# Conditioned token mixing, top-two mixture of experts with shared expert, adapter FFN

A Trainium2 kernel in raw Bass, and a series of changes to it. Each change is traced through the code, then its result is given.

Tokens are processed in 8 groups of 512. The tensor engine mixes each group in `condition(i)`, the scalar engine adds `bias` and stores `xtr`, and the tensor engine transposes it for the router and the shared expert. Routed experts then run over pairs of slot tiles, and a second feed-forward layer with adapters writes the output. Each engine runs its own instruction stream, and named semaphores order the streams; the experts' products are taken from high and low float32r parts in `three`. Many buffers share addresses: the early buffers lie inside `w13h`, and the PSUM banks pass from one stage to the next.

## The inputs

The reference program's inputs, by name, type and shape:

~~~text
x: float32 [128, 32, 256]
itok_B_0_7: int32 [128]
fside_8xS_0: float32 [8, 32]
itok_B_0_6: int32 [128]
L0_cond_weights: float32 [8, 32, 32]
L0_ffn_gate_w: float32 [8, 256]
L0_ffn_w1: float32 [8, 176, 256]
L0_ffn_w2: float32 [8, 256, 176]
L0_ffn_w3: float32 [8, 176, 256]
L0_ffn_sw1: float32 [352, 256]
L0_ffn_sw2: float32 [256, 352]
L0_ffn_sw3: float32 [352, 256]
L1_cond_W: float32 [256, 256]
L1_cond_A: float32 [8, 16, 256]
L1_cond_Bm: float32 [8, 256, 16]
L1_cond_scalings: float32 [8]
L1_ffn_w_gating: float32 [2, 256, 1024]
L1_ffn_w_linear: float32 [1024, 256]
~~~

## The kernel

This version passes the check below. Parts that the changes do not touch are left out, as marked.

~~~python
from contextlib import ExitStack
import numpy as np
import concourse.bass as bass
from concourse import mybir
F32 = mybir.dt.float32
F32R = mybir.dt.float32r
BF16 = mybir.dt.bfloat16
F16 = mybir.dt.float16
F8 = mybir.dt.float8e4
I32 = mybir.dt.int32
ALU = mybir.AluOpType
ACT = mybir.ActivationFunctionType
AX = mybir.AxisListType
P = 128
BATCH, CH, D = 128, 32, 256
TOK = BATCH * CH
TILES = TOK // P
GT = 4
GTOK = GT * P
GROUPS = TILES // GT
BPT = P // CH
E, INNER = 8, 176
SHARED = 2 * INNER
REST = INNER - P
LO_AT = 64
COLS = 32
HALF = GROUPS // 2
SC = 118
SCH = [(0, SC), (SC, SC), (2 * SC, SHARED - 2 * SC)]
KC = D // P
HID = 1024
HC = HID // P
SLOT_TILES = 2 * TILES + E
PAIRS = SLOT_TILES // 2
USED_TILES = 2 * TILES + E - 1
WORDS = SLOT_TILES // 8
W_STEPS = PAIRS // 2 - 2
WG_COLS = KC * 2 * HID // W_STEPS
WL_COLS = HC * D // W_STEPS
L1_PARTS = 4
WARM = 40
EARLY = GROUPS - 2
ENTRIES = 2 * TILES
FIRST_LANES = 36
POOL_WEIGHTS = 2
POOL_PLACES = 28
MASKED = -1e30
TROW = CH + 1
C_ID, C_LOW, C_BLK, _, C_ADAPTER, _, C_DESC, C_EXCL, C_J = 0, 128, 256, 260, 261, 262, 264, 272, 336
C_PACK = C_J + P
C_TOKEN = C_PACK + SLOT_TILES
C_COLS = C_TOKEN + TILES
MIDDLE = TOK // 2
FP8_MAX = 240.0
LAST = ((0, 2, 6), (2, 3, 7), (3, 4, 5))
def tiles_of(i):
    return min(2, USED_TILES - 2 * i)
def adaln_ffn(nc, front_in, adapters, consts, table, x, gate, sw13, sw2, rw13, rw2, l1w, scal, wgate, wlin, out, kept, slots_out):
    x_t = x.rearrange("(g j p) f -> g p j f", j=GT, p=P)
    out_t = out.rearrange("(g j p) f -> g p j f", j=GT, p=P)
    kept_t = kept.rearrange("(g j p) f -> g p j f", j=GT, p=P)
    slots_out_t = slots_out.rearrange("(t p) f -> p t f", p=P)
    ctx = ExitStack()
    with ctx:
        base = [(nc.sbuf_base + 63) // 64 * 64]
        def at(name, shape, dt, place=None):
            place = base if place is None else place
            size = int(np.prod(shape[1:])) * mybir.dt.size(dt)
            t = nc.alloc_sbuf_tensor_at(name, shape, dt, offset=place[0])
            place[0] += (size + 63) // 64 * 64
            return t
        def sem(name):
            return ctx.enter_context(nc.semaphore(name))
        def psum(name, shape, dt=F32):
            return ctx.enter_context(nc.psum_tensor(name, shape, dt))
        cst = at("cst", [P, C_COLS], F32)
        xres = at("xres", [P, TILES, D], F32)
        prob = at("prob", [P, 2, TILES], F32)
        slot = at("slot", [P, 2, TILES], I32)
        perm = at("perm", [P, SLOT_TILES], I32)
        amask = at("amask", [P, BATCH], F32)
        tword = at("tword", [1, WORDS], I32)
        early = [base[0]]
        tabr = at("tabr", [P, TROW, E], F32, early)
        hot = at("hot", [P, 2 * TILES, E], F32, early)
        wrow = at("wrow", [P, TILES, CH], F32, early)
        prod = at("prod", [P, GT, CH, E], F32, early)
        early[0] = base[0] + 4 * KC * SHARED * 4
        front = at("front", [P, 2 * TILES + E], I32, early)
        xtr_last = at("xtr_last", [P, GT, D], F32, early)
        bias_of = at("bias_of", [P, TILES, E], F32, early)
        bias = at("bias", [P, TILES], F32, early)
        gatew = at("gatew", [P, KC, E], F32, early)
        gate4 = at("gate4", [P, KC, HALF, COLS], F32, early)
        lraw = at("lraw", [P, 2, P], F32, early)
        scl = at("scl", [P, 1], F32, early)
        idi = at("idi", [P, BATCH], I32, early)
        w13h = at("w13h", [P, E, KC * SHARED], F32R)
        assert early[0] <= base[0], (early[0], base[0])
        w13l = at("w13l", [P, E, KC * SHARED], F32R)
        swst = at("swst", [P, KC * 2 * SHARED], F32, [base[0]])
        sw2st = at("sw2st", [P, 3 * D], F32, [base[0] + 8 * KC * SHARED])
        w2h = at("w2h", [P, E, 2 * D], F32R)
        w2l = at("w2l", [P, E, 2 * D], F32R)
        after_routed = base[0]
        w13raw = at("w13raw", [P, E, KC * SHARED], F32, [after_routed - 8 * 2 * D * E - 4 * KC * SHARED * E])
        w2raw = at("w2raw", [P, E, 2 * D], F32, [after_routed - 4 * 2 * D * E])
        xt_at = base[0]
        xtT = at("xtT", [P, GROUPS - 1, KC, GTOK], F32)
        pf = [xt_at]
        places = at("places", [P, ENTRIES, SLOT_TILES], F16, pf)
        lanes_rest = at("lanes_rest", [P, ENTRIES - FIRST_LANES, P], F16, pf)
        assert pf[0] <= xt_at + 16 * KC * GTOK, pf
        xtL = at("xtL", [P, GROUPS - 2, KC, GTOK], F32R, [xt_at])
        rings_at = base[0]
        hidden_at = rings_at + 4 * GT * D
        top_at = (nc.sbuf_usable_end - 8 * (KC * 2 * SHARED + 3 * D)) // 64 * 64
        top = [top_at]
        sw13h = at("sw13h", [P, KC, 2 * SHARED], F32R, top)
        sw13l = at("sw13l", [P, KC, 2 * SHARED], F32R, top)
        sw2h = at("sw2h", [SC, 3, D], F32R, top)
        sw2l = at("sw2l", [SC, 3, D], F32R, top)
        pr = [xt_at]
        l1st = at("l1st", [P, 4, D], F32, pr)
        wgst = at("wgst", [P, KC * 2 * HID], F32, pr)
        wlst = at("wlst", [P, HC * D], F32, pr)
        assert pr[0] == rings_at, (pr[0], rings_at)
        xg = at("xg", [P, 2, 2, D], F32, pr)
        xgh = at("xgh", [P, 2, 2 * KC * P], F32R, pr)
        xgl = at("xgl", [P, 2, 2 * KC * P], F32R, pr)
        silr = at("silr", [P, 2, INNER], F32, pr)
        hr = at("hr", [P, 3, P], F32, pr)
        hrh = at("hrh", [P, 2, 2, P], F32R, pr)
        hrl = at("hrl", [P, 2, P], F32R, pr)
        assert pr[0] <= rings_at + 40 * GTOK, (pr[0], rings_at)
        pr = [rings_at + 40 * GTOK]
        yr = at("yr", [P, 2, 2 * D], F32, pr)
        after_rings = pr[0]
        pc = [after_rings]
        l1h = at("l1h", [P, 4, D], F32R, pc)
        l1l = at("l1l", [P, 4, D], F32R, pc)
        wg8 = at("wg8", [P, KC, 2, HID], F8, pc)
        wl8 = at("wl8", [P, HC, D], F8, pc)
        px = [pc[0]]
        xtL_last = at("xtL_last", [P, KC, GTOK], F32R, [px[0]])
        xtT_last = at("xtT_last", [P, KC, GTOK], F32, px)
# ... lines 147 to 150 left out
        def xtr_of(g):
            return xtr[:, g] if g < GROUPS - 1 else xtr_last[:, :, :]
        def xT_of(g):
            return xtT[:, g] if g < GROUPS - 1 else xtT_last[:, :, :]
        def x_hi_of(i):
            return xsh[:, i % 2 if i <= EARLY else 0]
        def x_lo_of(i):
            return xtL[:, i] if i < EARLY else xsh[:, 1] if i == EARLY else xtL_last[:, :, :]
        def hidden(name, place):
            return (at("sil" + name, [SC, 2, GTOK], F32, place), at("hsf" + name, [SC, 2, GTOK], F32, place),
                    at("hsh" + name, [SC, 3, GTOK], F32R, place), at("hsl" + name, [SC, 3, GTOK], F32R, place))
# ... lines 162 to 208 left out
        xah = at("xah", [P, GTOK], F32R, q)
        xal = at("xal", [P, GTOK], F32R, q)
        h8 = at("h8", [P, 2, KC, GTOK], F8, q)
        gel = at("gel", [P, 2, GTOK], BF16, q)
        ff1 = at("ff1", [P, 2, GTOK], BF16, q)
        actb = at("actb", [P, 4, GTOK], BF16, q)
        act8 = at("act8", [P, HC, GTOK], F8, q)
        ob = at("ob", [P, GT, D], BF16, q)
        fin = at("fin", [P, 2, GT, D], F32, q)
        assert q[0] <= after_routed
        bank = [psum(f"bank{i}", [P, 512]) for i in range(8)]
        S = {}
        def s(name):
            if name not in S:
                S[name] = sem(name)
            return S[name]
        for name in ("ids_in front_in table_in const_in shapes_in gate_in sw_in hot_ready rows_ready c_link c_prep bias_made bias_ready "
                     "cond_done xt_ready T_done xtT_ready gate_spread raw_done raw_kept logit_psum "
                     "m_sub m_exp r_ob r_rank r_digits r_lanes r_places r_listed r_perm r_expert sw_hi sw_split "
                     "r_equal r_scaled xs_hi xs_split g_done u_done sil_ready h_ready hh_ready hs_split z_done z_added "
                     "rw_hi rw_split rw_split_pool "
                     "xr_T xr_hi xr_split up_done silr_ready hr_ready hr_T hr_hi hr_split y_done y_kept "
                     "l1_in l1_hi w_cast l1_ready y_stored "
                     "comb_a comb_done xm_T xm_hi xm_split xa_done xa_m xa_hi xa_split H_done h8_ready "
                     "gate_done up2_done gel_ready ff1_ready act_ready act8_ready down_done ob_ready fin_ready last_ready").split():
            s(name)
        x_first = [sem(f"x_first{h}") for h in range(2)]
        x_in = [sem(f"x_in{g}") for g in range(GROUPS)]
        rw_in = [sem(f"rw_in{e}") for e in range(E)]
        kept_early = sem("kept_early")
        kept_late = sem("kept_late")
        xg_in = [sem(f"xg_in{k}") for k in range(2)]
        y_out = [sem(f"y_out{k}") for k in range(2)]
        st_in = [sem(f"st_in{k}") for k in range(2)]
        first_in = [sem(f"first_in{j}") for j in range(GT)]
        yg_in = [sem(f"yg_in{k}") for k in range(2)]
        o_out = [sem(f"o_out{k}") for k in range(2)]
        ident = cst[:, C_ID:C_ID + P]
        def picks(t0, t1):
            shape = [P, t1 - t0, CH, E]
            return (tabr[:, 0:CH, :].unsqueeze(1).broadcast_to(shape),
                    hot[:, t0:t1, :].unsqueeze(2).broadcast_to(shape))
        block = ctx.enter_context(nc.Block())
        @block.sync
        def _(sp):
            sp.dma_start(tabr[:, :, :].rearrange("p j e -> p (j e)"), table).then_inc(s("table_in"), 16)
            sp.dma_start(xres[:, 0:2, :], x_t[0][:, 0:2, :]).then_inc(x_first[0], 16)
            def load_x(g):
                sp.dma_start(xres[:, g * GT:(g + 1) * GT, :], x_t[g]).then_inc(x_in[g], 16)
            def load_expert(e):
                for raw, src in ((w13raw, rw13), (w2raw, rw2)):
                    sp.dma_start(raw[:, e, :], src[:, e, :]).then_inc(rw_in[e], 16)
            def keep(g):
                sp.wait_ge(s("xt_ready"), g * GT + GT)
                sp.dma_start(kept_t[g], xtr_of(g)).then_inc(kept_early if g < GROUPS - 2 else kept_late, 16)
            for g in range(1, GROUPS):
                load_x(g)
            sp.dma_start(swst[:, :], sw13).then_inc(s("sw_in"), 16)
            sp.dma_start(sw2st[:, :], sw2).then_inc(s("sw_in"), 16)
            for g in range(GROUPS - 2):
                keep(g)
            for g in range(GROUPS - 2, GROUPS):
                load_expert(g - GROUPS + 2)
                keep(g)
            load_expert(2)
            load_expert(3)
            for e in range(4, E):
                sp.wait_ge(s("u_done"), e - 3)
                load_expert(e)
            sp.wait_ge(s("r_perm"), 1)
            sp.wait_ge(s("u_done"), EARLY * 3)
            sp.wait_ge(s("xs_split"), EARLY + 1)
            sp.dma_start(l1st[:, :, :], l1w).then_inc(s("l1_in"), 16)
            def load_step(p):
                if p >= 2:
                    sp.wait_ge(s("w_cast"), p - 1)
                for st, src, cols in ((wgst, wgate, WG_COLS), (wlst, wlin, WL_COLS)):
                    sp.dma_start(st[:, p * cols:(p + 1) * cols], src[:, p * cols:(p + 1) * cols]).then_inc(st_in[p % 2], 16)
            for i in range(PAIRS):
                if i % 2 == 0 and i // 2 < W_STEPS:
                    load_step(i // 2)
                sp.wait_ge(s("y_kept"), i + 1)
                n = tiles_of(i)
                sp.dma_start(slots_out_t[:, 2 * i:2 * i + n, :], yr[:, i % 2].rearrange("p (j f) -> p j f", j=2)[:, 0:n]).then_inc(y_out[i % 2], 16)
            for k in range(2):
                sp.wait_ge(y_out[k], 16 * PAIRS // 2)
            sp.sem_inc(s("y_stored"), 1)
            for g in range(GROUPS - 1):
                sp.wait_ge(s("fin_ready"), g * 2 + 2)
                sp.dma_start(out_t[g], fin[:, g % 2]).then_inc(o_out[g % 2], 16)
            for n, (j0, j1, _) in enumerate(LAST):
                sp.wait_ge(s("last_ready"), n + 1)
                sp.dma_start(out_t[GROUPS - 1][:, j0:j1, :], fin[:, 1, j0:j1, :]).then_inc(o_out[1], 16)
            sp.wait_ge(o_out[0], 16 * GROUPS // 2)
            sp.wait_ge(o_out[1], 16 * (GROUPS // 2 - 1 + len(LAST)))
        @block.gpsimd
        def _(pool):
            pool.memset(onesb[:, :], 1.0).then_inc(s("c_prep"), 1)
            pool.memset(segm[:, :, :], 1.0).then_inc(s("c_prep"), 1)
            pool.wait_ge(s("c_prep"), 2)
            pool.memset(segm[:, :, 0:1], 0.0).then_inc(s("c_prep"), 1)
            pool.wait_ge(s("hot_ready"), 1)
            pool.wait_ge(s("table_in"), 16)
            pool.tensor_tensor(bias_of[:, :, :], hot[:, TILES:, :], tabr[:, CH:TROW, :].broadcast_to([P, TILES, E]), ALU.mult
                               ).then_inc(s("bias_made"), 1)
            pool.memset(gate4[:, :, :, :], 0.0).then_inc(s("gate_spread"), 1)
            pool.wait_ge(s("gate_in"), 32)
            pool.wait_ge(s("gate_spread"), 1)
            for m in range(HALF):
                pool.tensor_copy(gate4[:, :, m, m * E:(m + 1) * E], gatew[:, :, :]).then_inc(s("gate_spread"), 1)
            pool.wait_ge(s("sw_in"), 32)
            for k in range(KC):
                pool.tensor_copy(sw13h[:, k, :], swst[:, k * 2 * SHARED:(k + 1) * 2 * SHARED]).then_inc(s("sw_hi"), 1)
            pool.wait_ge(s("xtT_ready"), 2)
            pool.tensor_copy(x_hi_of(0).rearrange("p a b -> p (a b)"), xT_of(0)[:, :, :].rearrange("p a b -> p (a b)")
                             ).then_inc(s("xs_hi"), 1)
            pool.tensor_copy(sw2h[:, :, :].rearrange("p a b -> p (a b)"), sw2st[0:SC, :]).then_inc(s("sw_hi"), 1)
            for e in range(POOL_WEIGHTS):
                pool.wait_ge(s("rw_hi"), e + 1)
# ... lines 328 to 348 left out
            def gather_tile(g, j):
                for k, buf in enumerate((ga, gb)):
                    pool.indirect_dma_start(out=buf[:, g % 2, j, :], out_offset=None, in_=slots_out,
                                            in_offset=bass.IndirectOffsetOnAxis(slot[:, k, g * GT + j:g * GT + j + 1], 0)
                                            ).then_inc(yg_in[g % 2] if g else first_in[j], 16)
            def gather(g):
                pool.wait_ge(s("comb_done"), (g - 1) * GT)
                for j in range(GT):
                    pool.wait_ge(s("gate_done"), (g - 2) * HC + 2 * j + 1)
                    gather_tile(g, j)
# ... lines 359 to 385 left out
        def _(act):
# ... lines 387 to 393 left out
            def conditioned(i):
                if i == 0:
                    act.wait_ge(s("bias_ready"), 1)
                for b in range(BPT):
                    act.wait_ge(s("cond_done"), i * BPT + b + 1)
                    act.activation(xtr_of(i)[:, b, :], bank[b][:, 0:D], ACT.Identity,
                                   bias=bias[:, i * GT + b:i * GT + b + 1]).then_inc(s("xt_ready"), 1)
            def shared_x_hi(i):
                act.wait_ge(s("xtT_ready"), i * 2 + 2)
# ... lines 403 to 407 left out
            def keep_xT(i):
                for c in range(KC):
                    act.wait_ge(s("T_done"), i * KC + c + 1)
                    act.activation(xT_of(i)[:, c, :], bank[6 + c][:, :], ACT.Copy).then_inc(s("xtT_ready"), 1)
            def keep_raw(h):
                act.wait_ge(s("raw_done"), h + 1)
                act.activation(lraw[:, h, :], bank[4][:, 0:P], ACT.Copy).then_inc(s("raw_kept"), 1)
# ... lines 415 to 435 left out
            def shared_act(i, buffers=hidden_s, chunks=range(3), between=()):
                for c in chunks:
                    shared_silu(i, c, buffers)
                    shared_h_hi(i, c, buffers)
                    if between:
                        token_places(*between[c])
            def routed_weight_hi(i):
                act.wait_ge(rw_in[i], 32)
                act.activation(w13h[:, i, :], w13raw[:, i, :], ACT.Copy)
                act.activation(w2h[:, i, :], w2raw[:, i, :], ACT.Copy).then_inc(s("rw_hi"), 1)
            act.wait_ge(s("sw_split"), KC + 1)
            act.wait_ge(s("xt_ready"), TILES)
            keep_raw(1)
            routed_weight_hi(0)
# ... lines 450 to 479 left out
            def routed_x_hi(i, k):
                act.wait_ge(s("xr_T"), i + 1)
                n = tiles_of(i) * KC * P
                act.activation(xgh[:, k, 0:n], bank[3 - k][:, 0:n], ACT.Copy).then_inc(s("xr_hi"), 1)
            def routed_silu(i):
                for j in range(tiles_of(i)):
                    act.wait_ge(s("up_done"), 2 * i + j + 1)
                    act.activation(silr[:, j, :], bank[j][:, 0:INNER], ACT.Silu).then_inc(s("silr_ready"), 1)
# ... lines 488 to 503 left out
            def routed(i, k, first=False):
                routed_h_hi(i - 1)
                routed_x_hi(i + 1, k)
                routed_silu(i)
                routed_y(i - 1, k, first)
            def second_hi(q):
                act.wait_ge(s("l1_in"), 16)
                act.activation(l1h[:, q, :], l1st[:, q, :], ACT.Copy).then_inc(s("l1_hi"), 1)
# ... lines 512 to 529 left out
            def xa_hi(g):
                act.wait_ge(s("xa_m"), g + 1)
                act.activation(xah[:, :], xaf[:, :], ACT.Copy).then_inc(s("xa_hi"), 1)
# ... lines 533 to 545 left out
                               ACT.Copy).then_inc(s("ob_ready"), 1)
            def last_out():
                g = GROUPS - 1
                act.wait_ge(s("fin_ready"), g * 2)
                for n, (j0, j1, b) in enumerate(LAST):
                    act.wait_ge(s("down_done"), g * 2 + n + 1)
                    act.activation(ob[:, j0:j1, :].rearrange("p a b -> p (a b)"),
                                   bank[b][:, 0:(j1 - j0) * D], ACT.Copy).then_inc(s("ob_ready"), 1)
            def ffn(g, first=False, last=False):
                for c in range(HC):
                    gelu(g, c, first)
                    if c == 5 and not last:
                        x_hi(g + 1)
                if last:
                    last_out()
                    return
                xa_hi(g + 1)
                down_out(g, 0, first)
                down_out(g, 1, first)
            x_hi(0, True)
            xa_hi(0)
            ffn(0, first=True)
            for g in range(1, GROUPS - 1):
                ffn(g)
            ffn(GROUPS - 1, last=True)
        @block.vector
        def _(dve):
            links = [0]
            def link(ins):
                links[0] += 1
                ins.then_inc(s("c_link"), 1)
                dve.wait_ge(s("c_link"), links[0])
            dve.wait_ge(s("front_in"), 16)
            dve.tensor_tensor(hot[:, :, :], front[:, 0:2 * TILES].unsqueeze(2).broadcast_to([P, 2 * TILES, E]),
                              front[:, 2 * TILES:].bitcast(F32).unsqueeze(1).broadcast_to([P, 2 * TILES, E]), ALU.is_equal
                              ).then_inc(s("hot_ready"), 1)
            selected = [0]
            def select_rows(t0, t1):
                link(dve.tensor_tensor(prod[:, 0:t1 - t0], *picks(t0, t1), ALU.mult))
                dve.tensor_reduce(wrow[:, t0:t1, :].rearrange("p t j -> p (t j)"),
                                  prod[:, 0:t1 - t0].rearrange("p t j e -> p (t j) e"), AX.X, ALU.add
                                  ).then_inc(s("rows_ready"), 1)
                selected[0] += 1
                dve.wait_ge(s("rows_ready"), selected[0])
            def shared_x_lo(i):
                dve.wait_ge(s("xs_hi"), i + 1)
                if i == EARLY:
                    dve.wait_ge(s("u_done"), EARLY * 3)
                elif i <= 1:
                    dve.wait_ge(s("raw_done"), 1)
                dve.tensor_tensor(x_lo_of(i).rearrange("p a b -> p (a b)"), xT_of(i)[:, :, :].rearrange("p a b -> p (a b)"),
                                  x_hi_of(i).bitcast(F32).rearrange("p a b -> p (a b)"), ALU.subtract).then_inc(s("xs_split"), 1)
            dve.wait_ge(s("table_in"), 16)
            dve.wait_ge(s("hot_ready"), 1)
            select_rows(0, GT)
            dve.wait_ge(s("bias_made"), 1)
            dve.tensor_reduce(bias[:, :], bias_of[:, :, :], AX.X, ALU.add).then_inc(s("bias_ready"), 1)
            select_rows(GT, 2 * GT)
            def shared_weight_lo(k):
                dve.wait_ge(s("sw_hi"), k + 1)
                if k < KC:
                    dve.tensor_tensor(sw13l[:, k, :], swst[:, k * 2 * SHARED:(k + 1) * 2 * SHARED],
                                      sw13h[:, k, :].bitcast(F32), ALU.subtract).then_inc(s("sw_split"), 1)
                else:
                    dve.tensor_tensor(sw2l[:, :, :].rearrange("p a b -> p (a b)"), sw2st[0:SC, :],
                                      sw2h[:, :, :].bitcast(F32).rearrange("p a b -> p (a b)"), ALU.subtract
                                      ).then_inc(s("sw_split"), 1)
            for i in range(2, GROUPS):
                select_rows(i * GT, (i + 1) * GT)
            dve.wait_ge(s("shapes_in"), 16)
            dve.wait_ge(s("const_in"), 16)
            dve.tensor_scalar(lowb[:, :], cst[:, C_LOW:C_LOW + P], -1.0, None, ALU.add)
            dve.tensor_copy(seq[:, :], cst[:, C_J:C_J + P])
            shared_weight_lo(0)
            shared_weight_lo(1)
            dve.wait_ge(s("gate_in"), 32)
            dve.wait_ge(s("ids_in"), 16)
            dve.tensor_scalar(amask[:, :], idi[:, :], cst[:, C_ADAPTER:C_ADAPTER + 1], scl[:, 0:1],
                              ALU.is_equal, ALU.mult)
            shared_weight_lo(2)
            shared_x_lo(0)
            shared_x_lo(1)
            def shared_mul(i, chunks=range(3), buffers=hidden_s):
                for c in chunks:
                    hidden_mul(i, c, buffers)
                    hidden_lo(i, c, buffers)
            def hidden_mul(i, c, buffers=hidden_s):
                sil, hsf, _, _ = buffers
                rows, b = SCH[c][1], c % 2
                dve.wait_ge(s("sil_ready"), i * 3 + c + 1)
                dve.wait_ge(s("u_done"), i * 3 + c + 1)
                if i or c == 2:
                    dve.wait_ge(s("hs_split"), i * 3 + c // 2)
                dve.tensor_tensor(hsf[0:rows, b, :], sil[0:rows, b, :], bank[2 + b][0:rows, :],
                                  ALU.mult).then_inc(s("h_ready"), 1)
            def hidden_lo(i, c, buffers=hidden_s):
                _, hsf, hsh, hsl = buffers
                rows, b = SCH[c][1], c % 2
                dve.wait_ge(s("hh_ready"), i * 3 + c + 1)
                dve.tensor_tensor(hsl[0:rows, c, :], hsf[0:rows, b, :], hsh[0:rows, c, :].bitcast(F32),
                                  ALU.subtract).then_inc(s("hs_split"), 1)
            def add_shared(i, halves=range(2)):
                for h in halves:
                    dve.wait_ge(s("z_done"), i * 2 + h + 1)
                    rows = xres[:, bass.ds(i * GT + 2 * h, 2), :].rearrange("p a b -> p (a b)")
                    dve.tensor_tensor(rows, rows, bank[6 + h][:, :], ALU.add).then_inc(s("z_added"), 1)
            def routed_weight_lo(i):
                dve.wait_ge(s("rw_hi"), i + 1)
                for raw, hi, lo in ((w13raw, w13h, w13l), (w2raw, w2h, w2l)):
                    ins = dve.tensor_tensor(lo[:, i, :], raw[:, i, :], hi[:, i, :].bitcast(F32), ALU.subtract)
                ins.then_inc(s("rw_split"), 1)
            def over_e(v):
                return v.unsqueeze(2).broadcast_to([P, TILES, E])
            desc = cst[:, C_DESC:C_DESC + E].unsqueeze(1).broadcast_to([P, TILES, E])
            def logit(h):
                return bank[5][:, h * P:(h + 1) * P].rearrange("p (j m e) -> p m j e", j=GT, m=HALF)
            def half(v, h):
                return v[:, h * TILES // 2:(h + 1) * TILES // 2]
# ... lines 664 to 672 left out
            def nearest(hot):
                link(dve.tensor_reduce(s1[:, :], r3[:, :, :], AX.X, ALU.max))
                link(dve.tensor_tensor(hot, r3[:, :, :], over_e(s1[:, :]), ALU.is_equal))
# ... lines 676 to 719 left out
            def one_hot_lanes(c0, c1):
                dst = lanes_first[:, c0:c1, :] if c1 <= FIRST_LANES else lanes_rest[:, c0 - FIRST_LANES:c1 - FIRST_LANES, :]
                dve.tensor_tensor(dst, seq[:, :].unsqueeze(1).broadcast_to([P, c1 - c0, P]),
                                  lanef[:, c0:c1].unsqueeze(2).broadcast_to([P, c1 - c0, P]), ALU.is_equal
                                  ).then_inc(s("r_lanes"), c1 - c0)
            def one_hot_places(c0, c1):
                dve.tensor_tensor(places[:, c0:c1, :], seq[:, 0:SLOT_TILES].unsqueeze(1).broadcast_to([P, c1 - c0, SLOT_TILES]),
                                  placeh[:, c0:c1].unsqueeze(2).broadcast_to([P, c1 - c0, SLOT_TILES]), ALU.is_equal
                                  ).then_inc(s("r_equal"), c1 - c0)
            def probability(k, hot):
                link(dve.tensor_tensor(r1[:, :, :], r3[:, :, :], hot, ALU.mult))
                link(dve.tensor_reduce(prob[:, k, :], r1[:, :, :], AX.X, ALU.max))
# ... lines 732 to 834 left out
            def second_lo(q):
                dve.wait_ge(s("l1_hi"), q + 1)
                dve.tensor_tensor(l1l[:, q, :], l1st[:, q, :], l1h[:, q, :].bitcast(F32), ALU.subtract
                                  ).then_inc(s("l1_ready"), 1)
# ... lines 839 to 852 left out
            def combine_a(g, k, j):
                dve.scalar_tensor_tensor(ga[:, k, j, :], ga[:, k, j, :], prob[:, 0, bass.ds(g * GT + j, 1)],
                                         xres[:, bass.ds(g * GT + j, 1), :].rearrange("p a b -> p (a b)"),
                                         ALU.mult, ALU.add).then_inc(s("comb_a"), 1)
            def combine_b(g, k, j):
                dve.wait_ge(s("comb_a"), g * GT + j + 1)
                dve.scalar_tensor_tensor(xm[:, k, j, :], gb[:, k, j, :], prob[:, 1, bass.ds(g * GT + j, 1)],
                                         ga[:, k, j, :], ALU.mult, ALU.add).then_inc(s("comb_done"), 1)
            def gathered(g, k):
                dve.wait_ge(yg_in[k], g * 64 + 64 * k)
# ... lines 863 to 867 left out
            def xa_mask(g):
                nb = GT * BPT
                dve.wait_ge(s("xa_done"), g + 1)
                dve.tensor_tensor(xaf[:, :].rearrange("p (b c) -> p b c", b=nb), bank[4][:, :].rearrange("p (b c) -> p b c", b=nb),
                                  amask[:, bass.ds(g * nb, nb)].unsqueeze(2).broadcast_to([P, nb, CH]),
                                  ALU.mult).then_inc(s("xa_m"), 1)
            def xa_lo(g):
                dve.wait_ge(s("xa_hi"), g + 1)
                dve.tensor_tensor(xal[:, :], xaf[:, :], xah[:, :].bitcast(F32), ALU.subtract).then_inc(s("xa_split"), 1)
# ... lines 877 to 896 left out
            def to_act8(c):
                dve.tensor_scalar(act8[:, c, :], actb[:, c % 4, :], FP8_MAX, -FP8_MAX, ALU.min, ALU.max,
                                  saturate=False).then_inc(s("act8_ready"), 1)
            def first_a(j):
                dve.wait_ge(first_in[j], 32)
                combine_a(0, 0, j)
# ... lines 903 to 952 left out
        def _(pe):
            def three(dst, ah, al, bh, bl, first, last):
                pe.matmul(dst, al, bh, start=first, stop=False, skip_group_check=True)
                pe.matmul(dst, ah, bl, start=False, stop=False, skip_group_check=True)
                return pe.matmul(dst, ah, bh, start=False, stop=last, skip_group_check=True)
            def condition(i):
                pe.wait_ge(s("rows_ready"), i + 1)
                for sem_in in x_first if i == 0 else [x_in[i]]:
                    pe.wait_ge(sem_in, 16)
                for b in range(BPT):
                    if i >= 1:
                        pe.wait_ge(s("xt_ready"), (i - 1) * BPT + b + 1)
                    rows = slice(b * CH, (b + 1) * CH)
                    for j in range(GT):
# ... lines 967 to 969 left out
            def transpose_xt(i):
                if i >= 1:
                    pe.wait_ge(s("xtT_ready"), i * 2)
                for b in range(BPT):
                    pe.wait_ge(s("xt_ready"), i * BPT + b + 1)
                    for c in range(KC):
                        ins = pe.transpose(bank[6 + c][:, :].rearrange("p (j b r) -> p b j r", j=GT, b=BPT)[:, b],
                                           xtr_of(i)[:, b, c * P:(c + 1) * P], ident)
                        if b == BPT - 1:
                            ins.then_inc(s("T_done"), 1)
            def router(i):
                h, m = i // HALF, i % HALF
                pe.wait_ge(s("xtT_ready"), i * 2 + 2)
                if m == 0 and h:
                    pe.wait_ge(s("raw_kept"), h)
                for c in range(KC):
                    for j in range(GT):
                        ins = pe.matmul(bank[4][j * COLS:(j + 1) * COLS, 0:P], gate4[:, c, m, :],
                                        xT_of(i)[:, c, j * P:(j + 1) * P], start=(m == 0 and c == 0),
                                        stop=(m == HALF - 1 and c == KC - 1), tile_position=(0, j * COLS), skip_group_check=True)
                if m == HALF - 1:
                    ins.then_inc(s("raw_done"), 1)
            def logits(h):
                pe.wait_ge(s("raw_kept"), h + 1)
                pe.transpose(bank[5][:, h * P:(h + 1) * P], lraw[:, h, :], ident).then_inc(s("logit_psum"), 1)
# ... lines 995 to 1001 left out
                transpose_xt(i)
                if i == 1:
                    pe.wait_ge(s("gate_spread"), 1 + HALF)
                if i >= 1:
                    router(i - 1)
                if i == HALF + 1:
                    logits(0)
            def ranks():
                pe.wait_ge(s("r_ob"), 1)
                pe.matmul(bank[4][:, 0:TILES * E], lowb[:, :], ohb[:, :, :].rearrange("p e t -> p (e t)"),
                          start=True, stop=False, skip_group_check=True)
                pe.wait_ge(s("c_prep"), 3)
                pe.matmul(bank[4][:, 0:TILES * E], onesb[:, :], upto[:, :, :].rearrange("p e t -> p (e t)"),
                          start=False, stop=False, skip_group_check=True)
                pe.matmul(bank[4][:, TILES * E:TILES * E + E], onesb[:, :], upto[:, :, TILES - 1:TILES].rearrange("p e t -> p (e t)"),
                          start=False, stop=True, skip_group_check=True).then_inc(s("r_rank"), 1)
            def listed(c0, c1):
                for c in range(c0, c1):
                    pe.wait_ge(s("r_lanes"), c + 1)
                    if c < POOL_PLACES:
                        pe.wait_ge(s("r_places"), c + 1)
                    else:
                        pe.wait_ge(s("r_scaled"), c - POOL_PLACES + 1)
                    lane = lanes_first[:, c, :] if c < FIRST_LANES else lanes_rest[:, c - FIRST_LANES, :]
                    ins = pe.matmul(bank[5][:, 0:SLOT_TILES], lane, places[:, c, :],
                                    start=(c == 0), stop=(c == ENTRIES - 1), skip_group_check=True)
                if c1 == ENTRIES:
                    ins.then_inc(s("r_listed"), 1)
            def shared_up(i, first=False, parts=range(6)):
                if parts[0] == 0:
                    pe.wait_ge(s("xs_split"), i + 1)
                for part in parts:
                    c, factor = part // 2, part % 2
                    r0, rows = SCH[c]
                    if c >= 2 or not first:
                        pe.wait_ge(s("h_ready" if factor else "sil_ready"), i * 3 + (c - 1 if c >= 2 else 0))
                    col = factor * SHARED + r0
                    for k in range(KC):
                        ins = three(bank[2 * factor + c % 2][0:rows, :], sw13h[:, k, col:col + rows],
                                    sw13l[:, k, col:col + rows], x_hi_of(i)[:, k, :], x_lo_of(i)[:, k, :], k == 0, k == KC - 1)
                    ins.then_inc(s("u_done" if factor else "g_done"), 1)
            def shared_down(i, buffers=hidden_s, first=False, chunks=range(3)):
                _, _, hsh, hsl = buffers
                if not first and chunks[0] == 0:
                    pe.wait_ge(s("z_added"), i * 2)
                for c in chunks:
                    rows = SCH[c][1]
                    pe.wait_ge(s("hs_split"), i * 3 + c + 1)
                    for j in range(GT):
                        ins = three(bank[6 + j // 2][:, (j % 2) * D:(j % 2 + 1) * D],
                                    hsh[0:rows, c, j * P:(j + 1) * P], hsl[0:rows, c, j * P:(j + 1) * P],
                                    sw2h[0:rows, c, :], sw2l[0:rows, c, :], c == 0 and j % 2 == 0, c == 2)
                        if c == 2 and j % 2 == 1:
                            ins.then_inc(s("z_done"), 1)
            pe.wait_ge(s("sw_split"), KC + 1)
            pe.wait_ge(s("xt_ready"), (GROUPS - 1) * BPT + 1)
            shared_up(0, True, parts=[0])
            transpose_xt(GROUPS - 1)
            router(GROUPS - 2)
            shared_up(0, True, parts=[1])
            router(GROUPS - 1)
            shared_up(0, True, parts=[2])
            logits(1)
            shared_up(0, True, parts=range(3, 6))
            shared_down(0, first=True, chunks=range(2))
            shared_up(1, parts=range(2))
            shared_down(0, first=True, chunks=[2])
            ranks()
            for i in range(1, EARLY - 2):
                shared_up(i, parts=range(2, 6))
                shared_down(i, chunks=range(2))
                shared_up(i + 1, parts=range(2))
                shared_down(i, chunks=[2])
            shared_up(EARLY - 2, parts=range(2, 6))
            shared_down(EARLY - 2, chunks=range(2))
            shared_up(EARLY - 1, parts=[0])
            pe.wait_ge(s("m_sub"), 1)
            listed(0, 24)
            shared_up(EARLY - 1, parts=[1])
            listed(24, 44)
            shared_down(EARLY - 2, chunks=[2])
            listed(44, ENTRIES)
            shared_up(EARLY - 1, parts=range(2, 6))
            def routed_T(i, k, first=False):
                pe.wait_ge(xg_in[k], i * 16 - 16 * k + 16 * tiles_of(i))
                if not first:
                    pe.wait_ge(s("xr_split"), i - 1)
                for j in range(tiles_of(i)):
                    for c in range(KC):
                        col = (j * KC + c) * P
                        ins = pe.transpose(bank[3 - k][:, col:col + P], xg[:, k, j, c * P:(c + 1) * P], ident)
                ins.then_inc(s("xr_T"), 1)
            def routed_up(i, k, experts, first=False):
                pe.wait_ge(s("xr_split"), i + 1)
                if not first:
                    pe.wait_ge(s("hr_ready"), 2 * i)
                for j in range(tiles_of(i)):
                    for c in range(KC):
                        x_at = slice((j * KC + c) * P, (j * KC + c + 1) * P)
                        wh, wl = (w[:, bass.ds(experts[j], 1), c * SHARED:(c + 1) * SHARED].rearrange("p a f -> p (a f)")
                                  for w in (w13h, w13l))
                        ins = three(bank[j][:, 0:SHARED], xgh[:, k, x_at], xgl[:, k, x_at], wh, wl, c == 0, c == KC - 1)
                    ins.then_inc(s("up_done"), 1)
            def routed_hT(i, first=False):
                pe.wait_ge(s("hr_ready"), 2 * i + tiles_of(i))
                if not first:
                    pe.wait_ge(s("hr_split"), 2 * i)
                for j in range(tiles_of(i)):
                    pe.transpose(bank[4][:, j * P:(j + 1) * P], hr[:, j, :], ident)
                ins = pe.transpose(bank[7][:, 0:P], hr[:, 2, :], ident)
                ins.then_inc(s("hr_T"), 1)
# ... lines 1113 to 1129 left out
            def experts_of(q):
                word = pe.value_load(tword[0:1, q:q + 1], min_val=0, max_val=E ** 8 - 1)
                one = [(word // E ** m) % E for m in range(8)]
                return [one[m:m + 2] for m in range(0, 8, 2)]
# ... lines 1134 to 1225 left out
                def product(c, j, b, at):
                    return pe.matmul(bank[b][:, at * D:(at + 1) * D], act8[:, c, j * P:(j + 1) * P], wl8[:, c, :],
                                     start=(c == 0 and at == 0), stop=(c == HC - 1), skip_group_check=True)
# ... lines 1229 to 1261 left out
def _constants():
# ... lines 1263 to 1269 left out
    c[:, C_J:C_PACK] = np.arange(P)
    rows = np.arange(TOK).reshape(GROUPS, BPT, GT, CH).transpose(0, 2, 1, 3)
    c[:, C_TOKEN:] = rows.reshape(TILES, P).T - MIDDLE
    c[:, C_PACK:C_TOKEN] = E ** (np.arange(SLOT_TILES) % 8)
    return c
def _by_partition(a, parts=P):
    k = a.shape[-2] // parts
    a = a.reshape(*a.shape[:-2], k, parts, a.shape[-1])
    return np.moveaxis(a, -2, 0)
def kernel(x, itok_B_0_7, fside_8xS_0, itok_B_0_6, L0_cond_weights, L0_ffn_gate_w, L0_ffn_w1, L0_ffn_w2, L0_ffn_w3,
# ... lines 1280 to 1292 left out
    l1w = np.stack([L1_cond_W.T[:P], L1_cond_W.T[P:],
                    np.concatenate([L1_cond_A.reshape(P, D).T[:P], L1_cond_A.reshape(P, D).T[P:]], 1),
                    L1_cond_Bm.transpose(0, 2, 1).reshape(P, D)], 1)
    subjects = itok_B_0_7.reshape(GROUPS, GT, BPT)
    shapes = np.tile(np.arange(E, dtype=f), (P, 1))
    ins = {
# ... lines 1299 to 1302 left out
        "table": np.tile(table.transpose(1, 2, 0).reshape(CH, TROW * E), (BPT, 1)),
# ... lines 1304 to 1316 left out
    for name, a in ins.items():
        a = np.ascontiguousarray(a)
        arrays[f"in_{name}"] = a
        args.append(nc.dram_tensor(f"in_{name}", a.shape, mybir.dt.from_np(a.dtype), kind="ExternalInput").ap())
    out = nc.dram_tensor("out_x", (TOK, D), F32, kind="ExternalOutput").ap()
    kept = nc.dram_tensor("kept", (TOK, D), F32).ap()
    slots_out = nc.dram_tensor("slots_out", (USED_TILES * P, D), F32).ap()
# ... lines 1324 to 1327 left out
~~~

## The check

Each version is built for the chip and then run in the instruction-level simulator with its race detector on. The run must end, and the outputs must be finite and agree with the reference within bounds. A version can fail by a data race (a PSUM bank conflict among them), a semaphore race, a deadlock, NaN or inf, wrong values, a read of memory that it has not written, or a refusal by the build. The simulator fills memory that was never written with NaN and refuses most reads of bytes that still belong to an earlier tile.

## Change 1, to the kernel above

~~~diff
--- before.py
+++ after.py
@@ -88,6 +88,7 @@
         early[0] = base[0] + 4 * KC * SHARED * 4
         front = at("front", [P, 2 * TILES + E], I32, early)
         xtr_last = at("xtr_last", [P, GT, D], F32, early)
+        hot_out = at("hot_out", [P, TILES, E], F32, early)
         bias_of = at("bias_of", [P, TILES, E], F32, early)
         bias = at("bias", [P, TILES], F32, early)
         gatew = at("gatew", [P, KC, E], F32, early)
@@ -598,7 +599,7 @@
             dve.wait_ge(s("table_in"), 16)
             dve.wait_ge(s("hot_ready"), 1)
             select_rows(0, GT)
-            dve.wait_ge(s("bias_made"), 1)
+            dve.wait_ge(s("bias_made"), 2)
             dve.tensor_reduce(bias[:, :], bias_of[:, :, :], AX.X, ALU.add).then_inc(s("bias_ready"), 1)
             select_rows(GT, 2 * GT)
             def shared_weight_lo(k):
@@ -1054,7 +1055,6 @@
                         if c == 2 and j % 2 == 1:
                             ins.then_inc(s("z_done"), 1)
             pe.wait_ge(s("sw_split"), KC + 1)
-            pe.wait_ge(s("xt_ready"), (GROUPS - 1) * BPT + 1)
             shared_up(0, True, parts=[0])
             transpose_xt(GROUPS - 1)
             router(GROUPS - 2)
~~~

The change allocates `hot_out` among the early buffers, raises the `bias_made` wait from 1 to 2, and removes the tensor engine's `xt_ready` wait before the first `shared_up`. Two things are to be checked: whether `bias_made` reaches 2 without work behind that wait, and whether `conditioned(GROUPS - 1)` has finished reading `bank[0]` before `shared_up(0, True, parts=[0])` writes it.

The multiply into `bias_of` on the gpsimd engine carries `.then_inc(s("bias_made"), 1)` and executes once, which gives 1. The vector engine now asks for 2 before the reduction that raises `bias_ready`. `conditioned(0)` waits for `bias_ready` at 1, so `xt_ready` stays at 0, `transpose_xt(0)` cannot start, and `xtT_ready` stays at 0. The gpsimd queue holds at `pool.wait_ge(s("xtT_ready"), 2)`, and nothing behind that wait adds to `bias_made`. `select_rows(GT, 2 * GT)` is also behind the wait, so `rows_ready` stays at 1 and `condition(1)` waits for 2. Nothing in the kernel raises `bias_made` a second time, so the wait for 2 is never met and the other engines stop behind it.

`shared_up(0, True, parts=[0])` writes `bank[0]`, which `conditioned(7)` reads before raising `xt_ready` to 29. The waits in `condition(7)` reach only 28, and `sw_split` and `xs_split` do not depend on that read. Removing the wait leaves the pair unordered, a second fault. It is not met, because the tensor engine never passes `condition(1)`.

`hot_out` is neither read nor written, and the early region still ends inside `w13h`.

Verdict: it deadlocks.

Result: the version deadlocked.

~~~text
DeadlockException: Deadlock detected!
simulate(): machine quiescent with 23 timeline(s) still parked — deadlock:
  core 0 I-173: parked on SemWait { wait: SyncWait { sync_type: semaphore, id: 114, ant_name: Some("xt_ready"), wait_mode: sem_ge_imm, wait_value: Some(4), wait_reg: None }, receive_overhead_ns: 0 }
  core 0 I-2135: parked on SemWait { wait: SyncWait { sync_type: semaphore, id: 111, ant_name: Some("bias_made"), wait_mode: sem_ge_imm, wait_value: Some(2), wait_reg: None }, receive_overhead_ns: 7 }
  core 0 I-2136: parked on DeviceAcquire { device: Engine { engine: DVE, component: WAIT_STAGE }, role: OTHER, parts: DeviceParts { mask: 65535, mode: 0 } }
  core 0 I-2138: parked on DeviceAcquire { device: Engine { engine: DVE, component: WAIT_STAGE }, role: OTHER, parts: DeviceParts { mask: 65535, mode: 0 } }
[cut]
~~~

## Change 2, to the kernel above

~~~diff
--- before.py
+++ after.py
@@ -261,15 +261,23 @@
             def keep(g):
                 sp.wait_ge(s("xt_ready"), g * GT + GT)
                 sp.dma_start(kept_t[g], xtr_of(g)).then_inc(kept_early if g < GROUPS - 2 else kept_late, 16)
-            for g in range(1, GROUPS):
+            for g in range(1, 4):
                 load_x(g)
+            keep(0)
+            load_x(4)
             sp.dma_start(swst[:, :], sw13).then_inc(s("sw_in"), 16)
+            keep(1)
+            load_x(5)
             sp.dma_start(sw2st[:, :], sw2).then_inc(s("sw_in"), 16)
-            for g in range(GROUPS - 2):
+            keep(2)
+            load_x(6)
+            keep(3)
+            load_x(7)
+            keep(4)
+            keep(5)
+            for g in range(6, GROUPS):
                 keep(g)
-            for g in range(GROUPS - 2, GROUPS):
-                load_expert(g - GROUPS + 2)
-                keep(g)
+                load_expert(g - 6)
             load_expert(2)
             load_expert(3)
             for e in range(4, E):
~~~

The change interleaves the sync queue's `load_x`, `sw_in` and `keep` transfers, and issues the first two `load_expert` calls after their `keep` calls. Two things are to be checked: whether each `keep(g)` gets its `xt_ready` count from `x` groups loaded before it, and whether no work producing those counts needs `swst` or `sw2st`, whose loads are queued behind `keep(0)` and `keep(1)`.

`keep(g)` waits for `xt_ready` at 4g + 4, and `conditioned(g)` supplies the last four of those counts. The sync queue issues `load_x(1)` to `load_x(3)` ahead of `keep(0)`. For g from 4 to 7, `load_x(g)` follows `keep(g - 4)`, which needs counts only from groups 0 to g - 4, and comes before `keep(g)`. Every count therefore comes from groups already requested. `keep(6)` and `keep(7)` need 28 and 32, and no `load_expert` feeds those.

`swst` and `sw2st` now wait for 4 and 8 counts. Their first reader is the gpsimd engine, behind `pool.wait_ge(s("sw_in"), 32)`; by then it has raised `bias_made` and all five counts of `gate_spread`. The vector engine runs `bias_ready` and all eight `select_rows` before `shared_weight_lo(0)`. The scalar engine waits for `sw_split` directly before `act.wait_ge(s("xt_ready"), TILES)`, whose 32 counts come from its own earlier `conditioned` calls. `condition(0)` and `condition(1)` need `rows_ready`, `x` and earlier `xt_ready` counts, with no shared weight among them, so both loads are reached.

Verdict: it passes the check.

Result: the version passed the check.

## Change 3, on top of change 2

~~~diff
--- before.py
+++ after.py
@@ -1062,7 +1062,6 @@
                         if c == 2 and j % 2 == 1:
                             ins.then_inc(s("z_done"), 1)
             pe.wait_ge(s("sw_split"), KC + 1)
-            pe.wait_ge(s("xt_ready"), (GROUPS - 1) * BPT + 1)
             shared_up(0, True, parts=[0])
             transpose_xt(GROUPS - 1)
             router(GROUPS - 2)
~~~

The change removes the tensor engine's wait for `xt_ready` to reach `(GROUPS - 1) * BPT + 1` before the first `shared_up`. Two things are to be checked: whether `conditioned(GROUPS - 1)` has finished reading `bank[0]` before `shared_up(0, True, parts=[0])` writes it, and whether `transpose_xt(GROUPS - 1)` waits for each block of `xtr_last` by its own `xt_ready` counts.

`conditioned(7)` reads `bank[b][:, 0:D]` for b from 0 to 3 and raises `xt_ready` to 29 after its read of `bank[0]`. `shared_up(0, True, parts=[0])` has c = 0 and factor = 0, so its matmuls write `bank[0][0:118, :]`. The highest `xt_ready` count the tensor engine has waited for by then is 28, in `condition(7)`.

Its remaining waits do not cover the read. `sw_split` at 3 goes back to `sw_in` at 32, and the sync queue issues the later of those loads after `keep(1)`, at `xt_ready` 8. `xs_split` at 1 goes back to `xs_hi` and to `raw_done` at 1, which `router(3)` raises. So the scalar engine's read and the tensor engine's write of `bank[0]` share partitions 0 to 117 with nothing between them. The Trainium skill's PSUM page says that two engines on one bank and quadrant collide on the chip, without arbitration.

`transpose_xt(7)` waits for 29 to 32 before each block of `xtr_last`, so that place holds. It stands after `parts=[0]`, too late to protect `bank[0]`.

Verdict: it fails with a data race.

Result: the version failed with a data race.

~~~text
PsumBankConflict: PSUM bank conflict (core 0): PE WRITE(bank0) and the earlier Activation READ(bank0) both use PSUM bank 0, partitions 0-31, and nothing orders them: the earlier instruction is Activation instruction #49 and engine PE is only synchronized with Activation instructions through #48. Two engines may not access one 2048-byte PSUM bank within the same 32-partition quadrant at the same time, reads included and whether or not their bytes overlap (here partitions 0-127 on Activation and 0-117 on PE): the bank is one single-ported RAM per partition and the hardware does not arbitrate. On trn2 the NEFF runs to completion and NRT reports TRAINIUM_NC_ERROR_TYPE_PSUM_COLLISION (NRT_EXEC_COMPLETED_WITH_ERR, code 1004), a colliding read can return corrupted data and a colliding Activation or DVE write is mostly dropped; measured for every pairing of a PE write, an Activation read or write and a DVE read or write in one block, clean across quadrants and across banks. Order the two with a semaphore wait, or put them on different banks. (neuron-cc's scheduler fences such pairs, in a pass concourse does not run; Tile serializes the accesses to each PSUM bank.)
[cut]
~~~
